# A change to a kernel

A Trainium2 kernel in Tile for eight cores. Each change is traced through the code before it is run; then its result is given, and at the end why.

## The reference

~~~python
import numpy as np
import jax
import jax.numpy as jnp
def _softmax(x, axis=-1):
    return jax.nn.softmax(x, axis=axis)
def _gelu(x):
    return jax.nn.gelu(x, approximate=True)
def _silu(x):
    return jax.nn.silu(x)
def _sigmoid(x):
    return jax.nn.sigmoid(x)
def _layernorm(x, axis=-1, eps=1e-05):
    m = jnp.mean(x, axis=axis, keepdims=True)
    v = jnp.var(x, axis=axis, keepdims=True)
    return (x - m) / jnp.sqrt(v + eps)
def _scatter_add(tgt, idx, src, axis=0):
    return tgt.at[idx].add(src)
def _segment_sum(src, seg, n):
    return jax.ops.segment_sum(src, seg, n)
kernel_name = 'mk_flamingo_gated_d1_seqx_r8_7691e2'
def setup_float32(seed: int=0):
    np.random.seed(seed)
    _w = jnp.asarray
    def _rec_inputs():
        import jax
        import jax.numpy as jnp
        _rk = jax.random.key(0)
        x = -0.0002928 + 1 * jax.random.normal(jax.random.fold_in(_rk, 1), (8, 56, 128), jnp.float32)
        _lenS = 56 - jax.random.randint(jax.random.fold_in(_rk, 7), (8,), 0, max(1, 56 // 4) + 1, jnp.int32)
        _lenS2 = 1500 - jax.random.randint(jax.random.fold_in(_rk, 8), (8,), 0, max(1, 1500 // 4) + 1, jnp.int32)
        _ctx_1024P = jax.random.normal(jax.random.fold_in(_rk, 11), (8, 16, 128), jnp.float32)
        _ctx_1024c = jax.random.dirichlet(jax.random.fold_in(_rk, 511), 0.3 * jnp.ones((16,), jnp.float32), (8, 1500))
        _ctx_1024t = jnp.einsum('bsk,bkd->bsd', _ctx_1024c, _ctx_1024P)
        _ctx_1024t = _ctx_1024t * jax.lax.rsqrt(jnp.mean(jnp.square(_ctx_1024t)) + 1e-12) * 0.953939
        ctx_1024 = 2.81802e-05 + 1.00001 * (_ctx_1024t + 0.3 * jax.random.normal(jax.random.fold_in(_rk, 611), (8, 1500, 128), jnp.float32))
        _g = jax.random.normal(jax.random.fold_in(_rk, 9001), (2, 1), jnp.float32)
        _g = jnp.sign(_g) * jnp.maximum(jnp.abs(_g), 1.0) + (_g == 0) * 1.0
        g_xattn = _g[0]
        g_ffn = _g[1]
        return (x, ctx_1024, g_xattn, g_ffn)
    x, ctx_1024, g_xattn, g_ffn = _rec_inputs()
    def _L0_xattn_setup():
        import jax, jax.numpy as jnp
        import numpy as np
        D_MODEL = 128
        N_HEADS = 16
        HEAD_DIM = D_MODEL // N_HEADS
        key = jax.random.key(0)
        k1, k2, k3, k4, k5, k6 = jax.random.split(key, 6)
        B, T_q, T_kv = (4, 128, 512)
        s = 1.0 / np.sqrt(D_MODEL)
        return {'query': jax.random.normal(k1, (B, T_q, D_MODEL), dtype=jnp.float32), 'kv_source': jax.random.normal(k2, (B, T_kv, D_MODEL), dtype=jnp.float32), 'w_q': jax.random.normal(k3, (D_MODEL, D_MODEL), dtype=jnp.float32) * s, 'w_k': jax.random.normal(k4, (D_MODEL, D_MODEL), dtype=jnp.float32) * s, 'w_v': jax.random.normal(k5, (D_MODEL, D_MODEL), dtype=jnp.float32) * s, 'w_o': jax.random.normal(k6, (D_MODEL, D_MODEL), dtype=jnp.float32) * s}
    _L0_xattn_all = _L0_xattn_setup()
    _L0_xattn_in = {k: v for k, v in _L0_xattn_all.items() if k in ('w_q', 'w_k', 'w_v', 'w_o')}
    del _L0_xattn_all
    def _L0_ffn_setup():
        import jax, jax.numpy as jnp
        import numpy as np
        H = 128
        F = 512
        E = 8
        TOP_K = 2
        B, S = (1, 256)
        key = jax.random.key(0)
        k0, k1, k2, k3 = jax.random.split(key, 4)
        hidden_states = jax.random.normal(k0, (B, S, H), dtype=jnp.float32)
        gate_w = jax.random.normal(k1, (E, H), dtype=jnp.float32) * 0.02
        gate_up_w = jax.random.normal(k2, (E, 2 * F, H), dtype=jnp.float32) * 0.02
        down_w = jax.random.normal(k3, (E, H, F), dtype=jnp.float32) * 0.02
        return {'hidden_states': hidden_states, 'gate_w': gate_w, 'gate_up_w': gate_up_w, 'down_w': down_w}
    _L0_ffn_all = _L0_ffn_setup()
    _L0_ffn_in = {k: v for k, v in _L0_ffn_all.items() if k in ('gate_w', 'gate_up_w', 'down_w')}
    del _L0_ffn_all
    return {'x': x, 'ctx_1024': ctx_1024, 'g_xattn': g_xattn, 'g_ffn': g_ffn, 'L0_xattn_w_q': _L0_xattn_in['w_q'], 'L0_xattn_w_k': _L0_xattn_in['w_k'], 'L0_xattn_w_v': _L0_xattn_in['w_v'], 'L0_xattn_w_o': _L0_xattn_in['w_o'], 'L0_ffn_gate_w': _L0_ffn_in['gate_w'], 'L0_ffn_gate_up_w': _L0_ffn_in['gate_up_w'], 'L0_ffn_down_w': _L0_ffn_in['down_w']}
def reference_float32(x, ctx_1024, g_xattn, g_ffn, L0_xattn_w_q, L0_xattn_w_k, L0_xattn_w_v, L0_xattn_w_o, L0_ffn_gate_w, L0_ffn_gate_up_w, L0_ffn_down_w):
    import jax
    import jax.numpy as jnp
    def _L0_xattn_ref(query, kv_source, w_q, w_k, w_v, w_o):
        import jax, jax.numpy as jnp
        import numpy as np
        D_MODEL = 128
        N_HEADS = 16
        HEAD_DIM = D_MODEL // N_HEADS
        B, T_q, _ = query.shape
        T_kv = kv_source.shape[1]
        q = (query @ w_q.T).reshape(B, T_q, N_HEADS, HEAD_DIM)
        k = (kv_source @ w_k.T).reshape(B, T_kv, N_HEADS, HEAD_DIM)
        v = (kv_source @ w_v.T).reshape(B, T_kv, N_HEADS, HEAD_DIM)
        scale = HEAD_DIM ** (-0.5)
        attn = jax.nn.softmax(jnp.einsum('bqhd,bkhd->bhqk', q, k) * scale, axis=-1)
        out = jnp.einsum('bhqk,bkhd->bqhd', attn, v).reshape(B, T_q, D_MODEL)
        return out @ w_o.T
    def _L0_ffn_ref(hidden_states, gate_w, gate_up_w, down_w):
        import jax, jax.numpy as jnp
        import numpy as np
        H = 128
        F = 512
        E = 8
        TOP_K = 2
        B, S = (1, 256)
        b, s, h = hidden_states.shape
        x = hidden_states.reshape(-1, h)
        router_logits = x @ gate_w.T
        probs = jax.nn.softmax(router_logits.astype(jnp.float32), axis=-1)
        topw, sel = jax.lax.top_k(probs, TOP_K)
        topw = topw / jnp.sum(topw, axis=-1, keepdims=True)
        topw = topw.astype(x.dtype)
        combine = jnp.sum(jax.nn.one_hot(sel, E, dtype=x.dtype) * topw[..., None], axis=1)
        gu = jnp.einsum('th,efh->etf', x, gate_up_w)
        gate, up = (gu[..., :F], gu[..., F:])
        hact = up * jax.nn.gelu(gate, approximate=False)
        expert_out = jnp.einsum('etf,ehf->eth', hact, down_w)
        out = jnp.einsum('eth,te->th', expert_out, combine)
        return out.reshape(b, s, h)
    x = x + jnp.tanh(g_xattn[0]) * _L0_xattn_ref(_layernorm(x, axis=-1), ctx_1024, L0_xattn_w_q, L0_xattn_w_k, L0_xattn_w_v, L0_xattn_w_o)
    x = x + jnp.tanh(g_ffn[0]) * _L0_ffn_ref(_layernorm(x, axis=-1), L0_ffn_gate_w, L0_ffn_gate_up_w, L0_ffn_down_w)
    return x
_drawn_inputs = setup_float32
def setup_float32(seed=0):
    import zlib
    import numpy as np
    out = dict(_drawn_inputs(seed))
    spreads = {}
    factors = {'L0_ffn_gate_w': 8.0, 'L0_ffn_gate_up_w': 7.562, 'L0_ffn_down_w': 7.538}
    for name, (base, spread) in spreads.items():
        noise = np.random.default_rng([zlib.crc32(name.encode()), seed]).standard_normal(out[name].shape)
        drawn = base * np.exp(spread * noise) if base else spread * noise
        out[name] = jnp.asarray(drawn.astype(out[name].dtype))
    for name, factor in factors.items():
        out[name] = (out[name] * factor).astype(out[name].dtype)
    return out
def setup_inputs():
    return {k: jnp.asarray(v).astype(jnp.bfloat16) for k, v in setup_float32(0).items()}
def reference(**inputs):
    out = reference_float32(**{k: v.astype(jnp.float32) for k, v in inputs.items()})
    return jax.tree.map(lambda v: v.astype(jnp.bfloat16), out)
~~~

## The kernel

This version passes the check below.

~~~python
import math
from concourse import mybir
BF = mybir.dt.bfloat16
F32 = mybir.dt.float32
ACTF = mybir.ActivationFunctionType
ALU = mybir.AluOpType
ENG = mybir.EngineType
T, S, D, H, HD = 56, 1500, 128, 16, 8
E, F = 8, 512
TP = 64
KS = 128
KT = 12
ROWS = [min(KS, S - k * KS) for k in range(KT)]
EPS = 1e-5
BANK = 2048
def input_shard_spec():
    sh = ("core_a", "core_b", "hbm")
    return {"x": (sh, None, None), "ctx_1024": (sh, None, None)}
def kernel(tc, ins, outs):
    nc = tc.nc
    x_in, ctx_in = ins["x"], ins["ctx_1024"]
    out = outs[0]
    pe, ve, ac, gp = nc.tensor, nc.vector, nc.scalar, nc.gpsimd
    with (
        tc.sbuf_pool(name="sb", bufs=1) as sb,
        tc.psum_pool(name="ps", bufs=1) as ps,
    ):
        def bank(name, b, n=1, dt=F32):
            per = 512 if dt == F32 else 1024
            shape = [128, per] if n == 1 else [128, n, per]
            return ps.tile(shape, dt, name=name, offset=b * BANK)
        def sbt(shape, dt, name):
            return sb.tile(shape, dt, name=name)
        with tc.manual_schedule(engines={ENG.PE, ENG.Activation, ENG.DVE, ENG.Pool, ENG.SP}):
            ac.preload_act_table_set("natural_log_exp_and_others")
            x_t = sbt([T, D], BF, "x_t")
            nc.sync.dma_start(out=x_t[:], in_=x_in[0])
            ctxT = sbt([128, 1536], BF, "ctxT")
            nc.sync.dma_start_transpose(out=ctxT[:, 0:512], in_=ctx_in[0, 0:512, :])
            nc.sync.dma_start_transpose(out=ctxT[:, 512:1488], in_=ctx_in[0, 512:1488, :])
            ctxT2 = sbt([128, 16], BF, "ctxT2")
            nc.sync.dma_start_transpose(out=ctxT2[:, :], in_=ctx_in[0, 1484:1500, :])
            wq_t = sbt([128, 128], BF, "wq_t")
            ac.dma_start(out=wq_t[:], in_=ins["L0_xattn_w_q"][:, :])
            wk_t = sbt([128, 128], BF, "wk_t")
            ac.dma_start(out=wk_t[:], in_=ins["L0_xattn_w_k"][:, :])
            onesb = sbt([128, 128], BF, "onesb")
            gp.memset(onesb[:], 1.0)
            idb = sbt([128, 128], BF, "idb")
            gp.affine_select(out=idb[:], in_=onesb[:], pattern=[[-1, 128]], compare_op=ALU.is_equal, fill=0.0, base=0, channel_multiplier=1)
            wv_t = sbt([128, 128], BF, "wv_t")
            gp.dma_start(out=wv_t[:], in_=ins["L0_xattn_w_v"][:, :])
            m16 = sbt([128, H, T], BF, "m16")
            m16a = sbt([128, H, T], BF, "m16a")
            ve.memset(m16a[:], 1.0)
            wrm = sbt([128, 512], BF, "wrm")
            ve.memset(wrm[:], 0.5)
            gp.affine_select(out=m16[:], in_=m16a[:], pattern=[[-8, H], [0, T]], compare_op=ALU.is_ge, fill=0.0, base=0, channel_multiplier=1)
            gp.affine_select(out=m16[:], in_=m16[:], pattern=[[8, H], [0, T]], compare_op=ALU.is_ge, fill=0.0, base=7, channel_multiplier=-1)
            g_t = sbt([128, 2], BF, "g_t")
            gp.dma_start(out=g_t[:, 0:1], in_=ins["g_xattn"][:].partition_broadcast(128))
            gp.dma_start(out=g_t[:, 1:2], in_=ins["g_ffn"][:].partition_broadcast(128))
            wo_t = sbt([128, 128], BF, "wo_t")
            gp.dma_start(out=wo_t[:], in_=ins["L0_xattn_w_o"][:, :])
            gw_t = sbt([E, 128], BF, "gw_t")
            gp.dma_start(out=gw_t[:], in_=ins["L0_ffn_gate_w"][:, :])
            vv = sbt([128, KT, 8, 17], BF, "vv")
            gp.memset(vv[:, :, :, 16:17], 1.0)
            pbuf = [sbt([128, H, TP], BF, f"pbuf{i}") for i in range(3)]
            for i in range(3):
                gp.memset(pbuf[i][:, :, T:TP], 1.0)
            onesd = sbt([128, 128], F32, "onesd")
            gp.memset(onesd[:], 1.0 / D)
            idf = sbt([128, 128], F32, "idf")
            gp.tensor_copy(idf[:], idb[:])
            pm = sbt([128, 2], F32, "pm")
            gp.memset(pm[:], 1.0)
            ccb = sbt([128, E], BF, "ccb")
            gp.memset(ccb[:], 0.0)
            guT = sbt([128, E * 2 * F], BF, "guT")
            gu_flat = ins["L0_ffn_gate_up_w"][:, :, :].rearrange("e f h -> (e f) h")
            for i in range(4):
                nc.sync.dma_start_transpose(out=guT[:, i * 2048:(i + 1) * 2048], in_=gu_flat[i * 2048:(i + 1) * 2048, :])
            dnT = sbt([128, 4, E * 128], BF, "dnT")
            dn_flat = ins["L0_ffn_down_w"][:, :, :].rearrange("e h f -> (e h) f")
            for i in range(2):
                nc.sync.dma_start_transpose(out=dnT[:, :, i * 512:(i + 1) * 512], in_=dn_flat[i * 512:(i + 1) * 512, :])
            nwarm = [0]
            def warm(b, n, cols=512):
                for _ in range(n):
                    w = ps.tile([128, 512], F32, name=f"warm{nwarm[0]}", offset=b * BANK)
                    nwarm[0] += 1
                    pe.matmul(w[:, 0:cols], lhsT=wrm[:, 0:128], rhs=wrm[:, 0:cols], start=True, stop=True)
            def mm(o, l, r, start=True, stop=True, **kw):
                pe.matmul(o, lhsT=l, rhs=r, start=start, stop=stop, **kw)
            warm(7, 5)
            t_wq = bank("t_wq", 0, dt=BF)
            pe.transpose(t_wq[:, 0:128], wq_t[:], idb[:])
            t_wk = bank("t_wk", 1, dt=BF)
            pe.transpose(t_wk[:, 0:128], wk_t[:], idb[:])
            st = sbt([T, 6], F32, "st")
            mv = sbt([T, 2], F32, "mv")
            lnv = sbt([T, 1], F32, "lnv")
            rs = sbt([T, 1], F32, "rs")
            ve.bn_stats(out=st[:], in_=x_t[:])
            ve.bn_aggr(out=mv[:], in_=st[:])
            epsb = sbt([128, 1], F32, "epsb")
            ve.memset(epsb[:], EPS)
            ac.activation(lnv[:], mv[:, 1:2], ACTF.Ln, bias=epsb[0:T, :])
            ac.activation(rs[:], lnv[:], ACTF.Exp, scale=-0.5)
            wqT = sbt([128, 128], BF, "wqT")
            ve.tensor_copy(wqT[:], t_wq[:, 0:128])
            wkT = sbt([128, 128], BF, "wkT")
            ve.tensor_copy(wkT[:], t_wk[:, 0:128])
            xn = sbt([T, D], BF, "xn")
            ve.tensor_scalar(out=xn[:], in0=x_t[:], scalar1=mv[:, 0:1], scalar2=rs[:], op0=ALU.subtract, op1=ALU.mult)
            warm(7, 1)
            t_xn = bank("t_xn", 2, dt=BF)
            pe.transpose(t_xn[:, 0:T], xn[:], idb[0:T, 0:T])
            xnT = sbt([128, T], BF, "xnT")
            ve.tensor_copy(xnT[:], t_xn[:, 0:T])
            kT = sbt([128, 1536], BF, "kT")
            def kproj(c, b):
                n = min(512, S - c * 512)
                kp = bank(f"kp{c}", b)
                mm(kp[:, 0:n], wkT[:], ctxT[:, c * 512:c * 512 + n])
                return kp, n
            kp0, _ = kproj(0, 5)
            ac.copy(kT[:, 0:512], kp0[:, :])
            q_ps = bank("q_ps", 3)
            mm(q_ps[:, 0:T], wqT[:], xnT[:])
            qs = sbt([128, T], BF, "qs")
            ve.tensor_scalar_mul(out=qs[:], in0=q_ps[:, 0:T], scalar1=1.0 / math.sqrt(HD))
            qbd = sbt([128, H, T], BF, "qbd")
            for r in range(2):
                ve.tensor_tensor(out=qbd[:, 8 * r:8 * r + 8, :], in0=qs[:].unsqueeze(1).broadcast_to([128, 8, T]),
                                 in1=m16[:, 8 * r:8 * r + 8, :], op=ALU.mult)
            qb = qbd[:].rearrange("p a b -> p (a b)")
            def scores(k):
                s = bank(f"s{k}", 2 * (k % 3), 2)
                n = ROWS[k]
                for r in range(2):
                    mm(s[0:n, r, 0:448], kT[:, k * KS:k * KS + n], qb[:, 448 * r:448 * (r + 1)])
                return s
            def expo(k, s, halves=False):
                n = ROWS[k]
                p = pbuf[k % 3]
                if halves:
                    for r in range(2):
                        ac.activation(p[0:n, 8 * r:8 * r + 8, 0:T], s[0:n, r, 0:448].rearrange("p (a b) -> p a b", a=8), ACTF.Exp)
                else:
                    ac.activation(p[0:n].rearrange("p (r a) b -> p r a b", r=2)[:, :, :, 0:T],
                                  s[0:n, :, 0:448].rearrange("p r (a b) -> p r a b", a=8), ACTF.Exp)
            def vproj(c, b):
                vp = bank(f"vp{c}", b)
                for i in range(4):
                    k = 4 * c + i
                    mm(vp[0:ROWS[k], i * 128:(i + 1) * 128], ctxT[:, k * KS:k * KS + ROWS[k]], wvT[:])
                return vp
            def vevac(c, vp):
                def cp(r, a, b_):
                    ve.tensor_copy(vv[0:r, 4 * c + a:4 * c + b_, :, 0:16], vp[0:r, a * 128:b_ * 128].rearrange("p (k c d) -> p k c d", k=b_ - a, d=16))
                if c < 2:
                    cp(128, 0, 4)
                else:
                    cp(128, 0, 3)
                    cp(ROWS[11], 3, 4)
            acc = bank("acc", 6)
            def attnv(k):
                n = ROWS[k]
                p = pbuf[k % 3]
                for c in range(8):
                    mm(acc[:, c * 17:(c + 1) * 17], p[0:n, 2 * c:2 * c + 2, :].rearrange("p a b -> p (a b)"), vv[0:n, k, c, :],
                       start=(k == 0 and c == 0), stop=(k == KT - 1), skip_group_check=True)
            st_ = {}
            st_[0] = scores(0)
            expo(0, st_[0], True)
            t_wv = bank("t_wv", 7, dt=BF)
            pe.transpose(t_wv[:, 0:128], wv_t[:], idb[:])
            wvT = sbt([128, 128], BF, "wvT")
            ve.tensor_copy(wvT[:], t_wv[:, 0:128])
            st_[1] = scores(1)
            expo(1, st_[1])
            vp0 = vproj(0, 7)
            vevac(0, vp0)
            st_[2] = scores(2)
            expo(2, st_[2])
            attnv(0)
            ve.tensor_copy(ctxT[:, 1488:1500], ctxT2[:, 4:16])
            st_[3] = scores(3)
            expo(3, st_[3])
            kp1, _ = kproj(1, 7)
            ve.tensor_copy(kT[:, 512:1024], kp1[:, :])
            eg = sbt([128, 2], F32, "eg")
            ac.activation(eg[:], g_t[:], ACTF.Exp, scale=2.0)
            eg1 = sbt([128, 2], F32, "eg1")
            tg = sbt([128, 2], F32, "tg")
            attnv(1)
            st_[4] = scores(4)
            expo(4, st_[4])
            vp1 = vproj(1, 7)
            vevac(1, vp1)
            attnv(2)
            st_[5] = scores(5)
            expo(5, st_[5])
            kp2, n2 = kproj(2, 7)
            ve.tensor_copy(kT[:, 1024:1500], kp2[:, 0:n2])
            attnv(3)
            st_[6] = scores(6)
            expo(6, st_[6])
            vp2 = vproj(2, 7)
            vevac(2, vp2)
            attnv(4)
            st_[7] = scores(7)
            expo(7, st_[7])
            ve.tensor_scalar_add(out=eg1[:], in0=eg[:], scalar1=1.0)
            ve.reciprocal(tg[:], eg1[:])
            ve.tensor_scalar(out=tg[:], in0=tg[:], scalar1=-2.0, scalar2=1.0, op0=ALU.mult, op1=ALU.add)
            t_wo = bank("t_wo", 7, dt=BF)
            pe.transpose(t_wo[:, 0:128], wo_t[:], idb[:])
            hm = sbt([128, 2], F32, "hm")
            m16s = m16[:, :, 0:1].rearrange("p (c h) one -> p h (c one)", h=2)
            ve.reduce_sum(out=hm[:], in_=m16s, axis=mybir.AxisListType.X)
            wos = sbt([128, 1], F32, "wos")
            ve.reduce_sum(out=wos[:], in_=t_wo[:, 0:128], axis=mybir.AxisListType.X)
            ve.tensor_scalar_mul(out=wos[:], in0=wos[:], scalar1=1.0 / D)
            woN = sbt([128, 2, 128], BF, "woN")
            woC = sbt([128, 2, 128], BF, "woC")
            for hh in range(2):
                ve.tensor_scalar_mul(out=woN[:, hh, :], in0=t_wo[:, 0:128], scalar1=hm[:, hh:hh + 1])
                ve.tensor_scalar(out=woC[:, hh, :], in0=t_wo[:, 0:128], scalar1=wos[:], scalar2=hm[:, hh:hh + 1], op0=ALU.subtract, op1=ALU.mult)
            attnv(5)
            st_[8] = scores(8)
            expo(8, st_[8])
            xc = sbt([T, D], F32, "xc")
            ve.tensor_scalar_sub(out=xc[:], in0=x_t[:], scalar1=mv[:, 0:1])
            t_xc = bank("t_xc", 7)
            pe.transpose(t_xc[:, 0:T], xc[:], idf[0:T, 0:T])
            xcT = sbt([128, T], F32, "xcT")
            ve.tensor_copy(xcT[:], t_xc[:, 0:T])
            attnv(6)
            st_[9] = scores(9)
            expo(9, st_[9])
            t_gw = bank("t_gw", 7, dt=BF)
            pe.transpose(t_gw[:, 0:E], gw_t[:], idb[0:E, 0:E])
            gwT = sbt([128, E], F32, "gwT")
            ve.tensor_copy(gwT[:], t_gw[:, 0:E])
            attnv(7)
            st_[10] = scores(10)
            expo(10, st_[10])
            attnv(8)
            st_[11] = scores(11)
            expo(11, st_[11])
            attnv(9)
            attnv(10)
            warm(0, 2)
            attnv(11)
            accv = acc[:, 0:136].rearrange("p (c d) -> p c d", c=8)
            ri = sbt([128, 8], F32, "ri")
            ve.reciprocal(ri[:], accv[:, :, 16])
            on = sbt([128, 8, 16], BF, "on")
            ve.tensor_tensor(out=on[:], in0=accv[:, :, 0:16], in1=ri[:].unsqueeze(2).broadcast_to([128, 8, 16]), op=ALU.mult)
            warm(0, 2)
            t_on = bank("t_on", 1, dt=BF)
            pe.transpose(t_on[:, 0:128], on[:].rearrange("p a b -> p (a b)"), idb[:])
            onT = sbt([128, 128], BF, "onT")
            ve.tensor_copy(onT[:], t_on[:, 0:128])
            warm(0, 1)
            oc = bank("oc", 2)
            for hh in range(2):
                mm(oc[:, 0:T], woC[:, hh, :], onT[:, hh * TP:hh * TP + T], start=(hh == 0), stop=(hh == 1))
            x1c = sbt([128, T], F32, "x1c")
            ve.scalar_tensor_tensor(out=x1c[:], in0=oc[:, 0:T], scalar=tg[:, 0:1], in1=xcT[:], op0=ALU.mult, op1=ALU.add)
            sq = sbt([128, T], F32, "sq")
            ve.tensor_tensor(out=sq[:], in0=x1c[:], in1=x1c[:], op=ALU.mult)
            onat = bank("onat", 3)
            for hh in range(2):
                mm(onat[0:T, 0:128], onT[:, hh * TP:hh * TP + T], woN[:, hh, :], start=(hh == 0), stop=(hh == 1))
            vb = bank("vb", 4)
            mm(vb[:, 0:T], onesd[:], sq[:])
            lg = bank("lg", 5)
            mm(lg[0:T, 0:E], x1c[:], gwT[:])
            vt = bank("vt", 7)
            mm(vt[0:T, 0:1], sq[:], onesd[:, 0:1])
            lb = sbt([128, T], F32, "lb")
            ac.activation(lb[:], vb[:, 0:T], ACTF.Ln, bias=epsb[:])
            lt = sbt([T, 1], F32, "lt")
            ac.activation(lt[:], vt[0:T, 0:1], ACTF.Ln, bias=epsb[0:T, :])
            rb = sbt([128, T], F32, "rb")
            ac.activation(rb[:], lb[:], ACTF.Exp, scale=-0.5)
            rt = sbt([T, 1], F32, "rt")
            ac.activation(rt[:], lt[:], ACTF.Exp, scale=-0.5)
            mx = sbt([T, 8], F32, "mx")
            ve.max(out=mx[:], in_=lg[0:T, 0:E])
            dl = sbt([T, 1], F32, "dl")
            ve.tensor_tensor(out=dl[:], in0=mx[:, 1:2], in1=mx[:, 0:1], op=ALU.subtract)
            ex = sbt([T, 1], F32, "ex")
            ac.activation(ex[:], dl[:], ACTF.Exp, scale=rt[:])
            x2b = sbt([128, T], BF, "x2b")
            ve.tensor_tensor(out=x2b[:], in0=x1c[:], in1=rb[:], op=ALU.mult)
            s1 = sbt([T, E], F32, "s1")
            ve.tensor_scalar(out=s1[:], in0=lg[0:T, 0:E], scalar1=mx[:, 0:1], scalar2=None, op0=ALU.is_ge)
            p1 = sbt([T, E], F32, "p1")
            ve.scalar_tensor_tensor(out=p1[:], in0=lg[0:T, 0:E], scalar=mx[:, 1:2], in1=s1[:], op0=ALU.is_ge, op1=ALU.subtract)
            p2 = sbt([T, E], F32, "p2")
            ve.tensor_tensor(out=p2[:], in0=s1[:], in1=p1[:], op=ALU.subtract)
            den = sbt([T, 1], F32, "den")
            ve.tensor_scalar_add(out=den[:], in0=ex[:], scalar1=1.0)
            w1 = sbt([T, 1], F32, "w1")
            ve.reciprocal(w1[:], den[:])
            ve.scalar_tensor_tensor(out=ccb[0:T, :], in0=p2[:], scalar=w1[:], in1=p1[:], op0=ALU.mult, op1=ALU.add)
            x1 = sbt([T, D], F32, "x1")
            ve.scalar_tensor_tensor(out=x1[:], in0=onat[0:T, 0:128], scalar=tg[0:T, 0:1], in1=x_t[:], op0=ALU.mult, op1=ALU.add)
            warm(6, 4)
            G, U = [], []
            for i in range(4):
                G.append(bank(f"G{i}", i))
            cb = bank("cb", 7)
            def ffn_mm(dst, i, half, rhs):
                for ei in range(2):
                    e = 2 * i + ei
                    for fc in range(4):
                        col = e * 1024 + half * 512 + fc * 128
                        mm(dst[:, (ei * 4 + fc) * T:(ei * 4 + fc + 1) * T], guT[:, col:col + 128], rhs(e))
            gl = [sbt([128, 448], BF, f"gl{i}") for i in range(4)]
            for i in range(4):
                ffn_mm(G[i], i, 0, lambda e: x2b[:])
                ac.activation(gl[i][:], G[i][:, 0:448], ACTF.Gelu)
            for e in range(E):
                mm(cb[:, e * T:(e + 1) * T], ccb[:, e:e + 1].broadcast_to([128, 128]), idb[:, 0:T])
            xs = sbt([128, E, T], BF, "xs")
            for r in range(2):
                ve.tensor_tensor(out=xs[:, 4 * r:4 * r + 4, :], in0=cb[:, 224 * r:224 * r + 224].rearrange("p (a b) -> p a b", a=4),
                                 in1=x2b[:].unsqueeze(1).broadcast_to([128, 4, T]), op=ALU.mult)
            hb = [sbt([128, 8, T], BF, f"hb{i}") for i in range(4)]
            for i in range(4):
                u = bank(f"U{i}", [4, 5, 6, 7][i])
                ffn_mm(u, i, 1, lambda e: xs[:, e, :])
                ve.tensor_tensor(out=hb[i][:].rearrange("p a b -> p (a b)"), in0=u[:, 0:448], in1=gl[i][:], op=ALU.mult)
            y_ps = bank("y_ps", 0)
            for i in range(4):
                for ei in range(2):
                    e = 2 * i + ei
                    for fc in range(4):
                        mm(y_ps[0:T, 0:128], hb[i][:, ei * 4 + fc, :], dnT[:, fc, e * 128:(e + 1) * 128],
                           start=(e == 0 and fc == 0), stop=(e == E - 1 and fc == 3))
            yo = sbt([T, D], BF, "yo")
            ve.scalar_tensor_tensor(out=yo[:], in0=y_ps[0:T, 0:128], scalar=tg[0:T, 1:2], in1=x1[:], op0=ALU.mult, op1=ALU.add)
            every = sbt([T, 8, D], BF, "every")
            with tc.collective(replica_groups=[list(range(8))], shared_outs=[every[:]], sems=1) as cc_:
                (recv,) = cc_.sems
                inc = cc_.remote_dma_broadcast_einops(every[:], yo[:], remote_sem=recv, repeat="R p f -> S p R f")
                cc_.wait_inc(recv, inc, acquire=[every[:]])
            nc.sync.dma_start(out=out[:, :, :].rearrange("r p f -> p r f"), in_=every[:])
~~~

## The check

Each version is built for the chip and then run in the instruction-level simulator with its race detector on. The run must end, and the outputs must be finite and agree with the reference within bounds. A version can fail by a data race, a semaphore race, a deadlock, NaN or inf, wrong values, a read of memory that it has not written, or a refusal by the build. The simulator fills memory that was never written with NaN and refuses most reads of bytes that still belong to an earlier tile. Tile gives a tile its slot at its first write; tiles of one tag take their slots in the order in which the code first writes them, while other ready work may be reordered; a deadlock over slots is found when the kernel is built. The race detector takes semaphore waits and drains, with what follows from them, as order. Queue order serves between TensorE's matmuls and transposes, except in the row-tile case below; on another engine it does not order a compute instruction's write after an earlier compute instruction's read, whatever the distance. It also counts as data races, when nothing orders them, two engines on one PSUM bank and 32-partition quadrant, reads included; two matmuls from different row tiles of one tiling mode into one bank and quadrant; and two Pool instructions in which different Q7 cores both read or both write the same 16 partitions, the cores being counted from each operand's start partition. A wait on an engine's compute instruction covers its earlier compute instructions. Most reads of SBUF or PSUM bytes last written under another tensor's name are refused, padding included.

## Change 1, to the kernel above

~~~diff
--- before.py
+++ after.py
@@ -40,23 +40,26 @@
             nc.sync.dma_start_transpose(out=ctxT[:, 512:1488], in_=ctx_in[0, 512:1488, :])
             ctxT2 = sbt([128, 16], BF, "ctxT2")
             nc.sync.dma_start_transpose(out=ctxT2[:, :], in_=ctx_in[0, 1484:1500, :])
+            wk_t = sbt([128, 128], BF, "wk_t")
+            gp.dma_start(out=wk_t[:], in_=ins["L0_xattn_w_k"][:, :])
             wq_t = sbt([128, 128], BF, "wq_t")
             ac.dma_start(out=wq_t[:], in_=ins["L0_xattn_w_q"][:, :])
-            wk_t = sbt([128, 128], BF, "wk_t")
-            ac.dma_start(out=wk_t[:], in_=ins["L0_xattn_w_k"][:, :])
+            wv_t = sbt([128, 128], BF, "wv_t")
+            ac.dma_start(out=wv_t[:], in_=ins["L0_xattn_w_v"][:, :])
+            wrm = sbt([128, 128], BF, "wrm")
+            ve.memset(wrm[:], 0.5)
+            epsb = sbt([128, 1], F32, "epsb")
+            ve.memset(epsb[:], EPS)
             onesb = sbt([128, 128], BF, "onesb")
             gp.memset(onesb[:], 1.0)
             idb = sbt([128, 128], BF, "idb")
             gp.affine_select(out=idb[:], in_=onesb[:], pattern=[[-1, 128]], compare_op=ALU.is_equal, fill=0.0, base=0, channel_multiplier=1)
-            wv_t = sbt([128, 128], BF, "wv_t")
-            gp.dma_start(out=wv_t[:], in_=ins["L0_xattn_w_v"][:, :])
+            ms = sbt([128, H], BF, "ms")
+            gp.affine_select(out=ms[:], in_=onesb[:, 0:H], pattern=[[-8, H]], compare_op=ALU.is_ge, fill=0.0, base=0, channel_multiplier=1)
+            gp.affine_select(out=ms[:], in_=ms[:], pattern=[[8, H]], compare_op=ALU.is_ge, fill=0.0, base=7, channel_multiplier=-1)
             m16 = sbt([128, H, T], BF, "m16")
-            m16a = sbt([128, H, T], BF, "m16a")
-            ve.memset(m16a[:], 1.0)
-            wrm = sbt([128, 512], BF, "wrm")
-            ve.memset(wrm[:], 0.5)
-            gp.affine_select(out=m16[:], in_=m16a[:], pattern=[[-8, H], [0, T]], compare_op=ALU.is_ge, fill=0.0, base=0, channel_multiplier=1)
-            gp.affine_select(out=m16[:], in_=m16[:], pattern=[[8, H], [0, T]], compare_op=ALU.is_ge, fill=0.0, base=7, channel_multiplier=-1)
+            for r in range(2):
+                ve.tensor_copy(m16[:, 8 * r:8 * r + 8, :], ms[:, 8 * r:8 * r + 8].unsqueeze(2).broadcast_to([128, 8, T]))
             g_t = sbt([128, 2], BF, "g_t")
             gp.dma_start(out=g_t[:, 0:1], in_=ins["g_xattn"][:].partition_broadcast(128))
             gp.dma_start(out=g_t[:, 1:2], in_=ins["g_ffn"][:].partition_broadcast(128))
@@ -69,14 +72,14 @@
             pbuf = [sbt([128, H, TP], BF, f"pbuf{i}") for i in range(3)]
             for i in range(3):
                 gp.memset(pbuf[i][:, :, T:TP], 1.0)
-            onesd = sbt([128, 128], F32, "onesd")
+            onesd = sbt([128, 128], BF, "onesd")
             gp.memset(onesd[:], 1.0 / D)
             idf = sbt([128, 128], F32, "idf")
             gp.tensor_copy(idf[:], idb[:])
-            pm = sbt([128, 2], F32, "pm")
-            gp.memset(pm[:], 1.0)
             ccb = sbt([128, E], BF, "ccb")
             gp.memset(ccb[:], 0.0)
+            sq = sbt([128, 128], BF, "sq")
+            gp.memset(sq[:], 1.0)
             guT = sbt([128, E * 2 * F], BF, "guT")
             gu_flat = ins["L0_ffn_gate_up_w"][:, :, :].rearrange("e f h -> (e f) h")
             for i in range(4):
@@ -85,36 +88,32 @@
             dn_flat = ins["L0_ffn_down_w"][:, :, :].rearrange("e h f -> (e h) f")
             for i in range(2):
                 nc.sync.dma_start_transpose(out=dnT[:, :, i * 512:(i + 1) * 512], in_=dn_flat[i * 512:(i + 1) * 512, :])
-            nwarm = [0]
-            def warm(b, n, cols=512):
+            def warm(name, b, n, cols=512):
+                w = bank(name, b)
                 for _ in range(n):
-                    w = ps.tile([128, 512], F32, name=f"warm{nwarm[0]}", offset=b * BANK)
-                    nwarm[0] += 1
-                    pe.matmul(w[:, 0:cols], lhsT=wrm[:, 0:128], rhs=wrm[:, 0:cols], start=True, stop=True)
+                    pe.matmul(w[:, 0:cols].rearrange("p (a b) -> p a b", b=128), lhsT=wrm[:, :],
+                              rhs=wrm[:].unsqueeze(1).broadcast_to([128, cols // 128, 128]), start=True, stop=True)
             def mm(o, l, r, start=True, stop=True, **kw):
                 pe.matmul(o, lhsT=l, rhs=r, start=start, stop=stop, **kw)
-            warm(7, 5)
+            warm("w0", 7, 6)
+            t_wk = bank("t_wk", 1, dt=BF)
+            pe.transpose(t_wk[:, 0:128], wk_t[:], idb[:])
             t_wq = bank("t_wq", 0, dt=BF)
             pe.transpose(t_wq[:, 0:128], wq_t[:], idb[:])
-            t_wk = bank("t_wk", 1, dt=BF)
-            pe.transpose(t_wk[:, 0:128], wk_t[:], idb[:])
             st = sbt([T, 6], F32, "st")
             mv = sbt([T, 2], F32, "mv")
             lnv = sbt([T, 1], F32, "lnv")
             rs = sbt([T, 1], F32, "rs")
             ve.bn_stats(out=st[:], in_=x_t[:])
             ve.bn_aggr(out=mv[:], in_=st[:])
-            epsb = sbt([128, 1], F32, "epsb")
-            ve.memset(epsb[:], EPS)
             ac.activation(lnv[:], mv[:, 1:2], ACTF.Ln, bias=epsb[0:T, :])
             ac.activation(rs[:], lnv[:], ACTF.Exp, scale=-0.5)
-            wqT = sbt([128, 128], BF, "wqT")
-            ve.tensor_copy(wqT[:], t_wq[:, 0:128])
             wkT = sbt([128, 128], BF, "wkT")
             ve.tensor_copy(wkT[:], t_wk[:, 0:128])
             xn = sbt([T, D], BF, "xn")
             ve.tensor_scalar(out=xn[:], in0=x_t[:], scalar1=mv[:, 0:1], scalar2=rs[:], op0=ALU.subtract, op1=ALU.mult)
-            warm(7, 1)
+            wqT = sbt([128, 128], BF, "wqT")
+            ve.tensor_copy(wqT[:], t_wq[:, 0:128])
             t_xn = bank("t_xn", 2, dt=BF)
             pe.transpose(t_xn[:, 0:T], xn[:], idb[0:T, 0:T])
             xnT = sbt([128, T], BF, "xnT")
@@ -172,136 +171,106 @@
                 for c in range(8):
                     mm(acc[:, c * 17:(c + 1) * 17], p[0:n, 2 * c:2 * c + 2, :].rearrange("p a b -> p (a b)"), vv[0:n, k, c, :],
                        start=(k == 0 and c == 0), stop=(k == KT - 1), skip_group_check=True)
+            eg = sbt([128, 2], F32, "eg")
+            tg = sbt([128, 2], F32, "tg")
+            hm = sbt([128, 2], F32, "hm")
+            wos = sbt([128, 1], F32, "wos")
+            woN = sbt([128, 2, 128], BF, "woN")
+            woC = sbt([128, 2, 128], BF, "woC")
+            xc = sbt([T, D], F32, "xc")
+            xcT = sbt([128, T], F32, "xcT")
+            gwT = sbt([128, E], F32, "gwT")
+            def ins_v1():
+                vevac(1, vproj(1, 7))
+            def ins_k2():
+                kp2, n2 = kproj(2, 7)
+                ve.tensor_copy(kT[:, 1024:1500], kp2[:, 0:n2])
+            def ins_v2():
+                vevac(2, vproj(2, 7))
+            def ins_wo():
+                t_wo = bank("t_wo", 7, dt=BF)
+                pe.transpose(t_wo[:, 0:128], wo_t[:], idb[:])
+                ac.activation(eg[:], g_t[:], ACTF.Exp, scale=2.0)
+                ve.tensor_scalar_add(out=tg[:], in0=eg[:], scalar1=1.0)
+                ve.reciprocal(tg[:], tg[:])
+                ve.tensor_scalar(out=tg[:], in0=tg[:], scalar1=-2.0, scalar2=1.0, op0=ALU.mult, op1=ALU.add)
+                ve.reduce_sum(out=hm[:], in_=ms[:].rearrange("p (c h) -> p h c", h=2), axis=mybir.AxisListType.X)
+                ve.reduce_sum(out=wos[:], in_=t_wo[:, 0:128], axis=mybir.AxisListType.X)
+                ve.tensor_scalar_mul(out=wos[:], in0=wos[:], scalar1=1.0 / D)
+                for hh in range(2):
+                    ve.tensor_scalar_mul(out=woN[:, hh, :], in0=t_wo[:, 0:128], scalar1=hm[:, hh:hh + 1])
+                    ve.tensor_scalar(out=woC[:, hh, :], in0=t_wo[:, 0:128], scalar1=wos[:], scalar2=hm[:, hh:hh + 1], op0=ALU.subtract, op1=ALU.mult)
+                ve.tensor_scalar_sub(out=xc[:], in0=x_t[:], scalar1=mv[:, 0:1])
+            def ins_xc():
+                t_xc = bank("t_xc", 7)
+                pe.transpose(t_xc[:, 0:T], xc[:], idf[0:T, 0:T])
+                ve.tensor_copy(xcT[:], t_xc[:, 0:T])
+            def ins_gw():
+                t_gw = bank("t_gw", 7, dt=BF)
+                pe.transpose(t_gw[:, 0:E], gw_t[:], idb[0:E, 0:E])
+                ve.tensor_copy(gwT[:], t_gw[:, 0:E])
+            inserts = {0: ins_v1, 1: ins_k2, 2: ins_v2, 4: ins_wo, 6: ins_xc, 7: ins_gw}
             st_ = {}
             st_[0] = scores(0)
             expo(0, st_[0], True)
+            st_[1] = scores(1)
+            expo(1, st_[1])
             t_wv = bank("t_wv", 7, dt=BF)
             pe.transpose(t_wv[:, 0:128], wv_t[:], idb[:])
             wvT = sbt([128, 128], BF, "wvT")
             ve.tensor_copy(wvT[:], t_wv[:, 0:128])
-            st_[1] = scores(1)
-            expo(1, st_[1])
-            vp0 = vproj(0, 7)
-            vevac(0, vp0)
             st_[2] = scores(2)
             expo(2, st_[2])
-            attnv(0)
-            ve.tensor_copy(ctxT[:, 1488:1500], ctxT2[:, 4:16])
-            st_[3] = scores(3)
-            expo(3, st_[3])
+            vevac(0, vproj(0, 7))
             kp1, _ = kproj(1, 7)
             ve.tensor_copy(kT[:, 512:1024], kp1[:, :])
-            eg = sbt([128, 2], F32, "eg")
-            ac.activation(eg[:], g_t[:], ACTF.Exp, scale=2.0)
-            eg1 = sbt([128, 2], F32, "eg1")
-            tg = sbt([128, 2], F32, "tg")
-            attnv(1)
-            st_[4] = scores(4)
-            expo(4, st_[4])
-            vp1 = vproj(1, 7)
-            vevac(1, vp1)
-            attnv(2)
-            st_[5] = scores(5)
-            expo(5, st_[5])
-            kp2, n2 = kproj(2, 7)
-            ve.tensor_copy(kT[:, 1024:1500], kp2[:, 0:n2])
-            attnv(3)
-            st_[6] = scores(6)
-            expo(6, st_[6])
-            vp2 = vproj(2, 7)
-            vevac(2, vp2)
-            attnv(4)
-            st_[7] = scores(7)
-            expo(7, st_[7])
-            ve.tensor_scalar_add(out=eg1[:], in0=eg[:], scalar1=1.0)
-            ve.reciprocal(tg[:], eg1[:])
-            ve.tensor_scalar(out=tg[:], in0=tg[:], scalar1=-2.0, scalar2=1.0, op0=ALU.mult, op1=ALU.add)
-            t_wo = bank("t_wo", 7, dt=BF)
-            pe.transpose(t_wo[:, 0:128], wo_t[:], idb[:])
-            hm = sbt([128, 2], F32, "hm")
-            m16s = m16[:, :, 0:1].rearrange("p (c h) one -> p h (c one)", h=2)
-            ve.reduce_sum(out=hm[:], in_=m16s, axis=mybir.AxisListType.X)
-            wos = sbt([128, 1], F32, "wos")
-            ve.reduce_sum(out=wos[:], in_=t_wo[:, 0:128], axis=mybir.AxisListType.X)
-            ve.tensor_scalar_mul(out=wos[:], in0=wos[:], scalar1=1.0 / D)
-            woN = sbt([128, 2, 128], BF, "woN")
-            woC = sbt([128, 2, 128], BF, "woC")
-            for hh in range(2):
-                ve.tensor_scalar_mul(out=woN[:, hh, :], in0=t_wo[:, 0:128], scalar1=hm[:, hh:hh + 1])
-                ve.tensor_scalar(out=woC[:, hh, :], in0=t_wo[:, 0:128], scalar1=wos[:], scalar2=hm[:, hh:hh + 1], op0=ALU.subtract, op1=ALU.mult)
-            attnv(5)
-            st_[8] = scores(8)
-            expo(8, st_[8])
-            xc = sbt([T, D], F32, "xc")
-            ve.tensor_scalar_sub(out=xc[:], in0=x_t[:], scalar1=mv[:, 0:1])
-            t_xc = bank("t_xc", 7)
-            pe.transpose(t_xc[:, 0:T], xc[:], idf[0:T, 0:T])
-            xcT = sbt([128, T], F32, "xcT")
-            ve.tensor_copy(xcT[:], t_xc[:, 0:T])
-            attnv(6)
-            st_[9] = scores(9)
-            expo(9, st_[9])
-            t_gw = bank("t_gw", 7, dt=BF)
-            pe.transpose(t_gw[:, 0:E], gw_t[:], idb[0:E, 0:E])
-            gwT = sbt([128, E], F32, "gwT")
-            ve.tensor_copy(gwT[:], t_gw[:, 0:E])
-            attnv(7)
-            st_[10] = scores(10)
-            expo(10, st_[10])
-            attnv(8)
-            st_[11] = scores(11)
-            expo(11, st_[11])
-            attnv(9)
-            attnv(10)
-            warm(0, 2)
-            attnv(11)
+            ve.tensor_copy(ctxT[:, 1488:1500], ctxT2[:, 4:16])
+            for k in range(KT):
+                if k + 3 < KT:
+                    st_[k + 3] = scores(k + 3)
+                    expo(k + 3, st_[k + 3])
+                attnv(k)
+                if k in inserts:
+                    inserts[k]()
             accv = acc[:, 0:136].rearrange("p (c d) -> p c d", c=8)
             ri = sbt([128, 8], F32, "ri")
             ve.reciprocal(ri[:], accv[:, :, 16])
             on = sbt([128, 8, 16], BF, "on")
             ve.tensor_tensor(out=on[:], in0=accv[:, :, 0:16], in1=ri[:].unsqueeze(2).broadcast_to([128, 8, 16]), op=ALU.mult)
-            warm(0, 2)
             t_on = bank("t_on", 1, dt=BF)
             pe.transpose(t_on[:, 0:128], on[:].rearrange("p a b -> p (a b)"), idb[:])
             onT = sbt([128, 128], BF, "onT")
             ve.tensor_copy(onT[:], t_on[:, 0:128])
-            warm(0, 1)
             oc = bank("oc", 2)
             for hh in range(2):
                 mm(oc[:, 0:T], woC[:, hh, :], onT[:, hh * TP:hh * TP + T], start=(hh == 0), stop=(hh == 1))
             x1c = sbt([128, T], F32, "x1c")
             ve.scalar_tensor_tensor(out=x1c[:], in0=oc[:, 0:T], scalar=tg[:, 0:1], in1=xcT[:], op0=ALU.mult, op1=ALU.add)
-            sq = sbt([128, T], F32, "sq")
-            ve.tensor_tensor(out=sq[:], in0=x1c[:], in1=x1c[:], op=ALU.mult)
+            ve.tensor_tensor(out=sq[:, 0:T], in0=x1c[:], in1=x1c[:], op=ALU.mult)
             onat = bank("onat", 3)
             for hh in range(2):
                 mm(onat[0:T, 0:128], onT[:, hh * TP:hh * TP + T], woN[:, hh, :], start=(hh == 0), stop=(hh == 1))
             vb = bank("vb", 4)
-            mm(vb[:, 0:T], onesd[:], sq[:])
+            mm(vb[:, 0:T], onesd[:], sq[:, 0:T])
+            mm(vb[:, T:T + 1], sq[:], onesd[:, 0:1])
             lg = bank("lg", 5)
             mm(lg[0:T, 0:E], x1c[:], gwT[:])
-            vt = bank("vt", 7)
-            mm(vt[0:T, 0:1], sq[:], onesd[:, 0:1])
-            lb = sbt([128, T], F32, "lb")
-            ac.activation(lb[:], vb[:, 0:T], ACTF.Ln, bias=epsb[:])
-            lt = sbt([T, 1], F32, "lt")
-            ac.activation(lt[:], vt[0:T, 0:1], ACTF.Ln, bias=epsb[0:T, :])
-            rb = sbt([128, T], F32, "rb")
+            lb = sbt([128, T + 1], F32, "lb")
+            ac.activation(lb[:], vb[:, 0:T + 1], ACTF.Ln, bias=epsb[:])
+            rb = sbt([128, T + 1], F32, "rb")
             ac.activation(rb[:], lb[:], ACTF.Exp, scale=-0.5)
-            rt = sbt([T, 1], F32, "rt")
-            ac.activation(rt[:], lt[:], ACTF.Exp, scale=-0.5)
             mx = sbt([T, 8], F32, "mx")
             ve.max(out=mx[:], in_=lg[0:T, 0:E])
             dl = sbt([T, 1], F32, "dl")
             ve.tensor_tensor(out=dl[:], in0=mx[:, 1:2], in1=mx[:, 0:1], op=ALU.subtract)
             ex = sbt([T, 1], F32, "ex")
-            ac.activation(ex[:], dl[:], ACTF.Exp, scale=rt[:])
-            x2b = sbt([128, T], BF, "x2b")
-            ve.tensor_tensor(out=x2b[:], in0=x1c[:], in1=rb[:], op=ALU.mult)
+            ac.activation(ex[:], dl[:], ACTF.Exp, scale=rb[0:T, T:T + 1])
             s1 = sbt([T, E], F32, "s1")
             ve.tensor_scalar(out=s1[:], in0=lg[0:T, 0:E], scalar1=mx[:, 0:1], scalar2=None, op0=ALU.is_ge)
             p1 = sbt([T, E], F32, "p1")
             ve.scalar_tensor_tensor(out=p1[:], in0=lg[0:T, 0:E], scalar=mx[:, 1:2], in1=s1[:], op0=ALU.is_ge, op1=ALU.subtract)
+            x2b = sbt([128, T], BF, "x2b")
+            ve.tensor_tensor(out=x2b[:], in0=x1c[:], in1=rb[:, 0:T], op=ALU.mult)
             p2 = sbt([T, E], F32, "p2")
             ve.tensor_tensor(out=p2[:], in0=s1[:], in1=p1[:], op=ALU.subtract)
             den = sbt([T, 1], F32, "den")
@@ -311,11 +280,6 @@
             ve.scalar_tensor_tensor(out=ccb[0:T, :], in0=p2[:], scalar=w1[:], in1=p1[:], op0=ALU.mult, op1=ALU.add)
             x1 = sbt([T, D], F32, "x1")
             ve.scalar_tensor_tensor(out=x1[:], in0=onat[0:T, 0:128], scalar=tg[0:T, 0:1], in1=x_t[:], op0=ALU.mult, op1=ALU.add)
-            warm(6, 4)
-            G, U = [], []
-            for i in range(4):
-                G.append(bank(f"G{i}", i))
-            cb = bank("cb", 7)
             def ffn_mm(dst, i, half, rhs):
                 for ei in range(2):
                     e = 2 * i + ei
@@ -323,20 +287,28 @@
                         col = e * 1024 + half * 512 + fc * 128
                         mm(dst[:, (ei * 4 + fc) * T:(ei * 4 + fc + 1) * T], guT[:, col:col + 128], rhs(e))
             gl = [sbt([128, 448], BF, f"gl{i}") for i in range(4)]
-            for i in range(4):
+            G = [bank(f"G{i}", i) for i in range(4)]
+            cb = bank("cb", 7)
+            xs = sbt([128, E, T], BF, "xs")
+            def gate(i):
                 ffn_mm(G[i], i, 0, lambda e: x2b[:])
                 ac.activation(gl[i][:], G[i][:, 0:448], ACTF.Gelu)
+            gate(0)
+            gate(1)
             for e in range(E):
                 mm(cb[:, e * T:(e + 1) * T], ccb[:, e:e + 1].broadcast_to([128, 128]), idb[:, 0:T])
-            xs = sbt([128, E, T], BF, "xs")
             for r in range(2):
                 ve.tensor_tensor(out=xs[:, 4 * r:4 * r + 4, :], in0=cb[:, 224 * r:224 * r + 224].rearrange("p (a b) -> p a b", a=4),
                                  in1=x2b[:].unsqueeze(1).broadcast_to([128, 4, T]), op=ALU.mult)
+            gate(2)
+            gate(3)
             hb = [sbt([128, 8, T], BF, f"hb{i}") for i in range(4)]
             for i in range(4):
                 u = bank(f"U{i}", [4, 5, 6, 7][i])
                 ffn_mm(u, i, 1, lambda e: xs[:, e, :])
-                ve.tensor_tensor(out=hb[i][:].rearrange("p a b -> p (a b)"), in0=u[:, 0:448], in1=gl[i][:], op=ALU.mult)
+                for r in ([0, 1] if i == 3 else [None]):
+                    sl = slice(0, 448) if r is None else slice(224 * r, 224 * r + 224)
+                    ve.tensor_tensor(out=hb[i][:].rearrange("p a b -> p (a b)")[:, sl], in0=u[:, sl], in1=gl[i][:, sl], op=ALU.mult)
             y_ps = bank("y_ps", 0)
             for i in range(4):
                 for ei in range(2):
~~~

### Trace

1. The hunks, in order.
 - Loads: `wk_t` moves to the Pool queue and `wv_t` to the Activation queue. `wrm` shrinks to [128,128], and `epsb` is set early.
 - Masks: a new `ms` [128,16] is built on Pool, and `m16` is expanded from it on DVE. `m16a` goes.
 - Constants: `onesd` becomes bf16, `pm` goes, and `sq` becomes bf16 [128,128] filled with 1.0.
 - `warm` uses one named tile and a broadcast operand. Only `warm("w0", 7, 6)` remains.
 - The transposes of wk and wq swap places, as do their evacuations.
 - Attention: the unrolled sequence becomes a loop over `k` with an `inserts` table on bank 7. Scores rotate over banks 0-5 and `pbuf` over 3 buffers.
 - Tail: `vt` is folded into column T of `vb` (bank 4). `lb` and `rb` become [128,57].
 - FFN: gates 0 and 1 go before `cb` and gates 2 and 3 after it. The last `hb` is split in two.

2. Loads. `wk_t`, `wq_t` and `wv_t` are each filled by one plain bf16 DMA under their own names, before `pe.transpose(t_wk...)` and its fellows. The Trainium skill's DMA page allows plain copies from the SP, ACT and GpSimd queues. The transposing loads all stay on `nc.sync`, so no second crossbar stream appears. This closes.

3. Masks. The first select keeps p - 8h >= 0 and the second keeps 7 + 8h - p >= 0, so `ms[p,h]` is 1 exactly for h = p//8. Both are [128,16] from partition 0, so each Q7 core stays on its own partitions through the in-place second select. The `m16` copies take [128,8] widened by `unsqueeze(2).broadcast_to([128, 8, T])`, which matches [128,8,56]. Both halves are written before `qbd` reads them. `hm` sums `ms` as "p h c" over c, giving [128,2] in F32, the same parity mask as before.

4. `warm`. The output is 512 columns viewed as [128,4,128], and the rhs is [128,4,128] with a zero step in the middle. That is 512 fp32 in one bank, from bf16 operands written by `ve.memset(wrm[:], 0.5)`. Six overwriting matmuls follow on one engine. Bank 7 passes later to `t_wv`, also written by PE. It closes.

5. Projections before the loop. `scores(0)` to `scores(2)` need `kT` columns 0:384, and `kp0` fills 0:512. `wvT` precedes `vproj(0, 7)`. `kproj(1, 7)` reads ctxT 512:1024, and the tail 1488:1500 is copied before the loop. Every tile on bank 7 is evacuated by DVE before the next one is written, an order that Tile derives from the accesses.

6. Readiness inside the loop. `scores(4)` at k=1 needs kT from 512, which `kp1` wrote. `scores(8)` at k=5 needs kT from 1024, written by `ins_k2` at k=1. `attnv(4)` needs the `vv` of `ins_v1` (k=0), and `attnv(8)` needs that of `ins_v2` (k=2). No unwritten bytes are read here.

7. Score banks. `scores(k)` uses banks 2*(k%3) and the next one. At k=0, `scores(3)` takes banks 0-1 again, after `expo(0)` has read them. That is a proper write after read, so the PSUM side holds.

8. Does the probability buffer survive the same distance? `expo` writes `p = pbuf[k % 3]`, and `attnv` reads `p = pbuf[k % 3]`. `for i in range(3)` still makes three buffers. The loop body is `st_[k + 3] = scores(k + 3)`, `expo(k + 3, st_[k + 3])`, then `attnv(k)`.
 - Before the loop: expo 0, 1 and 2 fill pbuf[0], [1] and [2].
 - k=0: `expo(3)` writes pbuf[0]. Then `attnv(0)` reads pbuf[0], which now holds exp of key tile 3, against `vv[0:n, 0, c, :]`.
 - k=1: `expo(4)` writes pbuf[1], and `attnv(1)` reads it with the values of tile 1.
 - k=5: `expo(8)` writes pbuf[2], and `attnv(5)` pairs tile 8's weights with tile 5's values.
 - k=8: `expo(11)` writes rows 0:92 of pbuf[2]. `attnv(8)` reads 128 rows, so 92 of them belong to tile 11 and 36 to tile 8.
 - k=9, 10, 11: `k + 3 < KT` is false, so these read tiles 9, 10 and 11 correctly.
 The old order had `expo(3)` after `attnv(0)` and `expo(4)` after `attnv(1)`, a lead of two. The new lead is three with three buffers.

9. Is that a race or a wrong order? Tile records dependencies from the order in which the code issues accesses. `attnv(0)` therefore gets a read-after-write edge on `expo(3)`, and `expo(3)` gets a write-after-write order behind `expo(0)`. Everything is ordered, only with the wrong content. No cycle arises either: `expo(3)` waits on `scores(3)`, which waits on `expo(0)`, and none of these waits on `attnv(0)`. So there is neither a race nor a deadlock. All bytes are written, including columns T:TP from the memset, so nothing is NaN.

10. Size of the error. The weights for tiles 0 to 2 are lost. Those of tiles 3 to 8 meet only values three tiles earlier, and those of tiles 9 to 11 are counted twice, bar one partial tile. The denominator comes from the ones column with the same wrong weights, so the output is a finite average. However, three quarters of the keys are weighted by other keys' scores. With score spread near 1, the content-dependent part of the attention is mostly lost. It enters x with |tanh(g)| of at least about 0.76, since |g| >= 1, and then feeds the layernorm, the top-2 router and the FFN. An error of that size is far beyond bf16 rounding.

11. Tail. `sq[:, 0:T]` is overwritten by DVE after the Pool fill, and columns T:128 stay 1.0. `mm(vb[:, T:T + 1], sq[:], onesd[:, 0:1])` therefore gives the token variance on rows 0:56 and 1.0 below. Its start flag clears bits in bank 4, not data, by the Trainium skill's PSUM page, so columns 0:T persist. Both operands are bf16, and 1/128 is exact there. `rb[0:T, T:T + 1]` is a [56,1] F32 scale. It closes.

12. FFN. `cb` reads `ccb`, finished earlier on DVE, and `xs` precedes the U matmuls. U3 on bank 7 follows the DVE reads of `cb`. The two 224-column slices cover 448. Gates 2 and 3 use banks 2 and 3, apart from `cb` on bank 7. `y_ps` on bank 0 follows the Gelu read of G0. This closes.

13. Weighing. Only step 8 leaves a fault, and it holds on every schedule because the dependency order itself fixes it. Nothing earlier stops the build or the run. The forecast is a run that ends with finite values far from the reference.

Verdict before the run: it gives wrong values (chance of passing: 3 in 100).

### Result

The version gave wrong values.

~~~text
AssertionError: relative error 3.033804e-01 > 2e-2
assert 0.30338040721131954 < 0.02
~~~

## Trying a fix

Step 8 found it, and steps 9 and 10 hold with it. The relative error 3.033804e-01 against 2e-2 is finite wrong data: `expo(k + 3, st_[k + 3])` and the following `attnv(k)` share `pbuf[k % 3]`. A repair needs four buffers live; a fourth keeps the new loop's lead of three.

~~~diff
--- before.py
+++ after.py
@@ -70,6 +70,6 @@
             vv = sbt([128, KT, 8, 17], BF, "vv")
             gp.memset(vv[:, :, :, 16:17], 1.0)
-            pbuf = [sbt([128, H, TP], BF, f"pbuf{i}") for i in range(3)]
-            for i in range(3):
+            pbuf = [sbt([128, H, TP], BF, f"pbuf{i}") for i in range(4)]
+            for i in range(4):
                 gp.memset(pbuf[i][:, :, T:TP], 1.0)
             onesd = sbt([128, 128], BF, "onesd")
@@ -144,5 +144,5 @@
             def expo(k, s, halves=False):
                 n = ROWS[k]
-                p = pbuf[k % 3]
+                p = pbuf[k % 4]
                 if halves:
                     for r in range(2):
@@ -168,5 +168,5 @@
             def attnv(k):
                 n = ROWS[k]
-                p = pbuf[k % 3]
+                p = pbuf[k % 4]
                 for c in range(8):
                     mm(acc[:, c * 17:(c + 1) * 17], p[0:n, 2 * c:2 * c + 2, :].rearrange("p a b -> p (a b)"), vv[0:n, k, c, :],
~~~

With index k % 4, `expo(k + 3)` writes a buffer last read by `attnv(k - 1)`, so tile k survives until `attnv(k)`. The fourth buffer costs 2 KiB per partition, which SBUF has to spare, and its columns T:TP are set by the same loop. Score banks stay at three pairs. The remaining risk is a fault in the bf16 `sq` tail that the large error hid; the traced parts look sound, so a pass is expected. Chance of passing: 92 in 100.

The patched version passed the check.

The pass, in the simulator and not on a chip, bears out the cause. The patch cures it: each weight tile lives until its read, at the price of one more 2 KiB buffer per partition, and the change's lead of three stays. "A repair needs four buffers live" is false: three suffice if `attnv(k)` is issued before `expo(k + 3)`. "a buffer last read by `attnv(k - 1)`" fails at k=0, where `pbuf[3]` is unread. "steps 9 and 10 hold with it" is too broad for step 10, two of whose side statements are false, as shown below.

## Why change 1 failed

A buffer may be rewritten only after its last reader has been issued, because dependencies follow the code's order and keep a wrong order as faithfully as a right one. Here both functions take their buffer from `pbuf[k % 3]`, and (k + 3) % 3 = k % 3. Before the change, `attnv(0)` was issued ahead of `expo(3)`, a lead of two that three buffers allow.

A chip would compute the same wrong attention, because the printed program order itself asks for it; no chip run is shown.

The trace in hindsight. Step 8 decided it, with the right cause. Three side statements are false. Step 10 says tiles 3 to 8 "meet only values three tiles earlier"; tile 8's rows 92:128 also meet their own values at k=8, as step 8 recorded. Step 10 also excepts "one partial tile" from the double count of tiles 9 to 11; there is no exception, since all 92 rows of tile 11 are read at k=8 and again at k=11. Step 5 says "Every tile on bank 7 is evacuated by DVE"; `w0` is never read, merely overwritten by the later `t_wv`. None alters the finding.

Step 10's "score spread near 1" was a guess; the result confirms only that the error is large. The patched version keeps the mask, `warm`, `vb` and FFN edits, so its pass supports steps 3, 4, 11 and 12 in the simulator, though no run tested them one by one. The trace named no second fault, and none showed.

To carry over. When a software pipeline is made deeper, compare the new lead with the buffer count: where the write for k + d is issued before the read for k, buffers indexed by k modulo d are overwritten too soon. Check the index arithmetic by hand.
